# A change to a kernel

A Trainium2 kernel in raw Bass. Each change is traced through the code before it is run; then its result is given, and at the end why.

## The inputs

From the reference program:

~~~python
kernel_name = 'mk_conv_preact_d2_conv_nchw512_r2_0f2770'
~~~

The reference program's inputs, by name, type and shape:

~~~text
x: float32 [2, 256, 32, 32]
L0_conv_norm_w: float32 [256]
L0_conv_norm_b: float32 [256]
L0_conv_in_proj_w: float32 [1024, 256]
L0_conv_conv_w: float32 [512, 1, 4]
L0_conv_conv_b: float32 [512]
L0_conv_x_proj_w: float32 [48, 512]
L0_conv_dt_proj_w: float32 [512, 16]
L0_conv_dt_proj_b: float32 [512]
L0_conv_A_log: float32 [512, 16]
L0_conv_D: float32 [512]
L0_conv_out_proj_w: float32 [256, 512]
L1_conv_qkv_w: float32 [768, 256]
L1_conv_dw_w: float32 [768, 1, 5, 5]
L1_conv_pw_w: float32 [96, 8, 8]
L1_conv_proj_w: float32 [256, 512]
L1_conv_bn_gamma: float32 [256]
L1_conv_bn_beta: float32 [256]
L1_conv_bn_mean: float32 [256]
L1_conv_bn_var: float32 [256]
~~~

## The kernel

This version passes the check below. Parts that the changes do not touch are left out, as marked.

~~~python
from contextlib import ExitStack
import concourse.bass as bass
from concourse import mybir
ALU = mybir.AluOpType
ACT = mybir.ActivationFunctionType
F32 = mybir.dt.float32
BF16 = mybir.dt.bfloat16
P = 128
B = 2
C = 256
CT = C // P
HW = 32
L = HW * HW
HALF = 512
DI = 512
DT_ = DI // P
NS = 16
R = 16
XD = R + 2 * NS
KC = 4
OCT = P // NS
GT = P // OCT
NG = B * DT_
PARTS = 3
QC = 3 * C
QT = QC // P
HD = 8
PAD = 2
PW = HW + 2 * PAD
TAPS = 25
PE_TAPS = 7
DV_TAPS = TAPS - PE_TAPS
BLK = L // P
ORDER = (2, 3, 4, 5, 0, 1)
CAP = 2.0
LOG_A_CAP = 20.0
CLAMP = 10.0
EPS = 1e-5
EPS_ATT = 1e-15
def mamba_attention_kernel(nc, a, out):
    with ExitStack() as ctx:
        def sb(name, shape, dt=F32):
            return ctx.enter_context(nc.sbuf_tensor(name, shape, dt))
        def sem(name):
            return ctx.enter_context(nc.semaphore(name))
        X = sb("X", [P, B, CT, L])[:, :, :, :]
        arena = sb("arena", [P, 20480])
        mid = sb("mid", [P, 20480])
        def view(t, at, *shape):
            n = 1
            for s in shape:
                n *= s
            names = "abcd"[:len(shape)]
            pat = f"p ({' '.join(names)}) -> p {' '.join(names)}"
            return t[:, at:at + n].rearrange(pat, **dict(zip(names, shape)))
        XG = view(arena, 0, B, CT, L)
        SQ = view(arena, 4096, B, CT, L)
        RS = view(arena, 8192, B, L)
        XIN = view(arena, 10240, 2, L + KC)
        CA = view(arena, 12296, 2, L)
        XDB = view(arena, 17408, B, L)
        DTF = view(arena, 0, 2, L)
        VV = view(arena, 2048, 2, L)
        DXF = view(arena, 4096, 2, L)
        DTR, DXR = arena[:, 6144:7168], arena[:, 7168:8192]
        dt_parts = arena[:, 8192:12288].bitcast(BF16).rearrange("p (r i l) -> p r i l", r=2, i=PARTS + 1)
        dx_parts = arena[:, 12288:15360].bitcast(BF16).rearrange("p (r i l) -> p r i l", r=2, i=PARTS)
        HT = arena[:, 15360:16384].bitcast(BF16).rearrange("p (r l) -> p r l", r=2)
        UM1 = arena[:, 19456:20480]
        def high(t):
            return t.bitcast(BF16).rearrange("p (l h) -> p l h", h=2)[:, :, 1]
        H = view(arena, 0, 4, L)
        G = view(arena, 4096, 8, L)
        stack = arena[:, 12288:20480].bitcast(BF16).rearrange("p (s k q l) -> p s k q l", s=2, k=2, q=4)
        XC = view(mid, 0, NG, L)
        SZ = view(mid, 8192, NG, L)
        BR = view(mid, 16384, B, L)
        CR = view(mid, 18432, B, L)
        PADB = arena[:, 0:B * QT * PW * PW].rearrange("p (b t y x) -> p b t y x", b=B, t=QT, y=PW)
        WT = view(arena, 15552, 2, PE_TAPS, P)
        ACC = view(arena, 18432, 2, HW, HW)
        XG2 = view(mid, 0, B, CT, L)
        QR = (view(mid, 4096, 4, L), view(mid, 0, 4, L))
        KT = view(mid, 8192, BLK, 4, P)
        VT = view(mid, 12288, BLK, 4, P + 1)
        TMP = view(mid, 16416, 2, L)
        DEN = mid[:, 18464:18464 + HALF]
        VKS = view(mid, 18976, 4, 2, P)
        WIN = sb("WIN", [P, CT, 2 * DI])
        LNB = WIN[:, :, :]
        WQ = WIN[:, :, 0:QC]
        WOUT = sb("WOUT", [P, DT_, C])
        WPR = sb("WPR", [P, 4, C])
        XPW = sb("XPW", [P, DT_, XD])
        DTW = sb("DTW", [P, DI])
        cst = sb("cst", [P, 6, P])
        GRP8, ONES, IDENT, REPB, REPC, MASK = (cst[:, i, :] for i in range(6))
        SELR = sb("SELR", [P, 4, 32])
        SELB = sb("SELB", [P, 4, P], BF16)
        SELX = X.rearrange("p b t l -> p (b t l)").bitcast(BF16).rearrange("p (g q j n) -> p g q j n", g=DT_, q=4, j=4)
        ALR = SZ[96:P].rearrange("p e l -> p (e l)").rearrange("p (o j n) -> p o j n", o=DT_ * 4, j=4)
        AC = sb("AC", [P, DI // OCT])
        COLS = sb("COLS", [P, 40])
        NW, NB = COLS[:, 0:2], COLS[:, 2:4]
        CW = COLS[:, 4:20].rearrange("p (t k) -> p t k", k=KC)
        CB, DTB, DD = COLS[:, 20:24], COLS[:, 24:28], COLS[:, 28:32]
        BNG, BNB, BNM, BNV = (COLS[:, 32 + 2 * i:34 + 2 * i] for i in range(4))
        DW = sb("DW", [P, QT, TAPS])
        PWN = sb("PWN", [P, QT, HD])
        PWB = sb("PWB", [P, QT, P])
        ST = sb("ST", [P, 4, 2, 6])
        MV = sb("MV", [P, 4, 2])
        GM = sb("GM", [P, 4])
        GV = sb("GV", [P, 4])
        GR = sb("GR", [P, 4])
        EPSC = sb("EPSC", [P, 1])
        EPSA = sb("EPSA", [P, 1])
        INV = sb("INV", [P, 2])
        SHF = sb("SHF", [P, 2])
        KS = sb("KS", [P, 4])
        PS = ctx.enter_context(nc.psum_tensor("PS", [P, 8, HALF], F32))
        def pair(k):
            return PS[:, 2 * k:2 * k + 2, :].rearrange("p a b -> p (a b)")
        def bank(k, c):
            return PS[:, 2 * k + c, :]
        dt_scratch = nc.dram_tensor("dt_parts", (NG, PARTS + 1, P, L), BF16, kind="Internal").ap()
        dx_scratch = nc.dram_tensor("dx_parts", (NG, PARTS, P, L), BF16, kind="Internal").ap()
        names = """ld_x ld_c ld_w0 ld_w1 eps_set pad_set
            gn_stat gn_self gn_mu_ps gn_dev gn_v gn_var_ps gn_ln gn_rstd gn_out
# ... lines 130 to 134 left out
            bc_dt bc_dx da_rd u_rd scan_rd g_rd red_ps y_add y_rd
            op_ps op_rd x1_rd
            pwb_rd pad_zero bn_ln bn_self bn_rd qkv_ps pad_rd q_rd tr_ps kv_rd one_set
            wt_rd acc_self acc_rd cv_ps cv_rd tmp_rd vk_ps ks_rd vks_rd nd_ps den_ln den_rd att_set o_rd pr_ps pr_rd st_out""".split()
        S = {n: sem(n) for n in names}
        dt_st = [S[f"dt_st{r}"] for r in range(2)]
        dx_st = [S[f"dx_st{r}"] for r in range(2)]
        stk_ld = [S["stk_ld0"], S["stk_ld1"]]
        TILE_PS = 1
        block = ctx.enter_context(nc.Block())
        n_w0 = 0
        def between(n, c):
            steps = {(1, 0): [("to_pixels", 4)], (2, 0): [("to_pixels", 5)], (3, 0): [("to_pixels", 6)],
                     (4, 0): [("to_pixels", 7)], (4, 1): [("states", 0)],
                     (5, 0): [("attend", 0)], (5, 1): [("attend", 1), ("to_pixels", 8)],
                     (6, 0): [("attend", 2), ("to_pixels", 9)], (6, 1): [("attend", 3), ("to_pixels", 10)],
                     (7, 0): [("attend", 4), ("to_pixels", 11)], (7, 1): [("attend", 5), ("to_pixels", 12)],
                     (8, 0): [("attend", 6)], (8, 1): [("attend", 7), ("to_pixels", 13)],
                     (9, 0): [("project", 0)], (9, 1): [("project", 1), ("to_pixels", 14)],
                     (10, 0): [("project", 2), ("to_pixels", 15)], (10, 1): [("project", 3), ("states", 1)],
                     (11, 0): [("attend", 8), ("attend", 9)],
                     (11, 1): [("attend", u) for u in range(10, 16)] + [("project", p) for p in range(4, 8)]}
            return steps.get((n, c), [])
        @block.sync
        def _(sp):
            for b in range(B):
                sp.dma_start(X[:, b], a["x"][b].rearrange("(t p) l -> p t l", p=P)).then_inc(S["ld_x"], 16)
            sp.dma_start(ALR, a["alogr"].rearrange("(z c) n -> z (c n)", z=1).broadcast_to([32, DI * NS])
                         .rearrange("p (o j n) -> p o j n", o=DT_ * 4, j=4)).then_inc(S["ld_alr"], 16)
            sp.dma_start(WIN[:, :, :], a["win"].rearrange("(t p) n -> p t n", p=P)).then_inc(S["ld_w0"], 16)
            sp.dma_start(XPW[:, :, :], a["xpw"].rearrange("(t p) n -> p t n", p=P)).then_inc(S["ld_w0"], 16)
            sp.wait_ge(S["pad_set"], 2)
            sp.dma_start(DTW[0:R, :], a["dtw"]).then_inc(S["ld_w0"], 16)
            sp.dma_start(AC[:, :], a["alog"]).then_inc(S["ld_w0"], 16)
            sp.dma_start(WOUT[:, :, :], a["wout"].rearrange("(t p) n -> p t n", p=P)).then_inc(S["ld_w0"], 16)
            sp.dma_start(WPR[:, :, :], a["wpr"].rearrange("(t p) n -> p t n", p=P)).then_inc(S["ld_w0"], 16)
            sp.dma_start(DW[:, :, :], a["dw"].rearrange("(t p) n -> p t n", p=P)).then_inc(S["ld_w0"], 16)
            sp.dma_start(PWN[:, :, :], a["pw"].rearrange("(t p) n -> p t n", p=P)).then_inc(S["ld_w0"], 16)
            sp.wait_ge(S["gn_out"], 4)
            for o in range(DT_ * 4):
                sp.dma_start(SELX[0:96, o // 4, o % 4], a["selb"][0:96]).then_inc(S["ld_sel"], 16)
            for e in range(NG):
                for part in ("hic_rd", "mid_rd", "dt_lo"):
                    sp.wait_ge(S[part], e + 1)
                sp.dma_start(dt_scratch[e].rearrange("i p l -> p i l"), dt_parts[:, e % 2]).then_inc(dt_st[e % 2], 16)
                for part in ("dxhi_rd", "dxmid_rd", "dx_lo"):
                    sp.wait_ge(S[part], e + 1)
                sp.dma_start(dx_scratch[e].rearrange("i p l -> p i l"), dx_parts[:, e % 2]).then_inc(dx_st[e % 2], 16)
            for r in range(2):
                sp.wait_ge(dt_st[r], 16 * NG // 2)
                sp.wait_ge(dx_st[r], 16 * NG // 2)
            sp.wait_ge(S["stk_zero"], 1)
            def load_stack(e, s, n):
                for k, scratch in enumerate((dt_scratch, dx_scratch)):
                    for i in range(PARTS + 1 - k):
                        sp.dma_start(stack[32 * i:32 * i + 32, s, k],
                                     scratch[e, i].rearrange("(q c) l -> c q l", c=32)).then_inc(stk_ld[s], 16)
            load_stack(0, 0, 0)
            load_stack(1, 1, 0)
            with sp.Fori(1, NG // 2) as n:
                for s in range(2):
                    sp.wait_ge(S["bc_dt"], 16 * (2 * n + s) - 16)
                    load_stack(2 * n + s, s, n)
            sp.wait_ge(S["dt_rd"], NG)
            sp.dma_start(WQ, a["wq"].rearrange("(t p) n -> p t n", p=P)).then_inc(S["ld_w1"], 16)
            sp.wait_ge(S["bc_dt"], GT * NG)
            for b in range(B):
                sp.dma_start(X[:, b], a["x"][b].rearrange("(t p) l -> p t l", p=P)).then_inc(S["ld_x1"], 16)
            for b in range(B):
                for m in range(CT):
                    sp.wait_ge(S["pr_rd"], 4 * b + 2 * m + 2)
                    sp.dma_start(out[b, m * P:(m + 1) * P, :], X[:, b, m]).then_inc(S["st_out"], 16)
            sp.wait_ge(S["st_out"], 16 * B * CT)
        @block.gpsimd
        def _(pool):
# ... lines 210 to 259 left out
            def mult_c(it, b, first):
                for t in range(GT):
                    pool.wait_ge(S["scan_rd"], GT * it + t + 1)
                    if not first or t >= 8:
                        pool.wait_ge(S["red_ps"], 4 * it + t // 4 - 1)
                    pool.tensor_tensor(G[:, t % 8], H[:, t % 4], CR[:, b], ALU.mult).then_inc(S["g_rd"], 1)
                    if t == 9 and not first:
                        gate(it - 1)
            def gate(it):
                pool.wait_ge(S["y_add"], it + 1)
                pool.wait_ge(S["sz_rd"], NG)
                pool.tensor_tensor(XC[:, it], XC[:, it], SZ[:, it], ALU.mult).then_inc(S["y_rd"], 1)
            pool.wait_ge(S["crep_rd"], B)
            pool.wait_ge(S["stk_zero"], 1)
# ... lines 274 to 280 left out
            for edge in (slice(0, PAD), slice(PAD + HW, PW)):
                pool.memset(images[:, :, edge, :], 0.0).then_inc(S["pad_zero"], 1)
                pool.memset(images[:, :, PAD:PAD + HW, edge], 0.0).then_inc(S["pad_zero"], 1)
            pool.wait_ge(S["op_ps"], B * CT)
            pool.memset(VT[:, :, :, P:P + 1], 1.0).then_inc(S["one_set"], 1)
            pool.wait_ge(S["red_ps"], 4 * NG)
            for n in range(B * QT):
                if n >= 2:
                    pool.wait_ge(S["cv_ps"], n - 1)
                t = ORDER[n % QT]
                pool.tensor_tensor(WT[:, n % 2], PWB[:, t:t + 1, :].broadcast_to([P, PE_TAPS, P]),
                                   DW[:, t, 0:PE_TAPS].unsqueeze(2).broadcast_to([P, PE_TAPS, P]), ALU.mult).then_inc(S["wt_rd"], 1)
        @block.scalar
        def _(act):
            act.dma_start(cst[:, :, :], a["cst"]).then_inc(S["ld_c"], 16)
            act.dma_start(SELR[:, :, :], a["selr"]).then_inc(S["ld_c"], 16)
# ... lines 297 to 299 left out
            def group_rstd(ph):
                act.wait_ge(S["gn_var_ps"], ph + 1)
                act.activation(GR[:, :], PS[:, 1, 0:4], ACT.Ln, bias=EPSC[:, :]).then_inc(S["gn_ln"], 1)
                act.wait_ge(S["gn_ln"], ph + 1)
                act.activation(GR[:, :], GR[:, :], ACT.Exp, scale=-0.5).then_inc(S["gn_rstd"], 1)
            def pixel_rstd(ph):
                for b in range(B):
                    n = B * ph + b
                    for t in range(CT):
                        act.wait_ge(S["ln_cent"], CT * n + t + 1)
                        act.activation(SQ[:, b, t], XG[:, b, t], ACT.Square).then_inc(S["ln_sq"], 1)
                    act.wait_ge(S["ln_var_ps"], n + 1)
                    act.activation(RS[:, b], pair(2 + b), ACT.Ln, bias=EPSC[:, :]).then_inc(S["ln_lnv"], 1)
                    act.wait_ge(S["ln_lnv"], n + 1)
                    act.activation(RS[:, b], RS[:, b], ACT.Exp, scale=-0.5).then_inc(S["ln_rstd"], 1)
            group_rstd(0)
            act.wait_ge(S["ld_w0"], 128)
            act.activation(AC[:, :], AC[:, :], ACT.Exp).then_inc(S["a_exp"], 1)
            pixel_rstd(0)
            def silu_xc(e):
                act.wait_ge(S["conv_out"], e + 1)
                act.activation(XC[:, e], CA[:, e % 2], ACT.Silu, bias=CB[:, e % DT_:e % DT_ + 1]).then_inc(S["xc_rd"], 1)
            act.wait_ge(S["pad_set"], 2)
            for b in range(B):
# ... lines 324 to 346 left out
            for i in range(NG + 1):
                if i < NG:
# ... lines 349 to 358 left out
                    act.wait_ge(S["sp_exp"], i + 1)
                    act.activation(LNB[:, i % 2], DTF[:, i % 2], ACT.Ln, bias=1.0).then_inc(S["sp_ln"], 1)
                if i >= 1:
                    e = i - 1
                    if e >= 2:
                        act.wait_ge(S["hic_rd"], e - 1)
                    act.wait_ge(S["dt_rd"], e + 1)
                    act.activation(HT[:, e % 2], high(DTF[:, e % 2]), ACT.Copy).then_inc(S["hi_rd"], 1)
                    if e >= 2:
                        act.wait_ge(dt_st[e % 2], 16 * (e // 2))
                        act.wait_ge(dx_st[e % 2], 16 * (e // 2))
                    act.wait_ge(S["dt_r"], e + 1)
                    act.activation(dt_parts[:, e % 2, 1], high(DTR), ACT.Copy).then_inc(S["mid_rd"], 1)
                    act.wait_ge(S["dx_rd"], e + 1)
                    act.activation(dx_parts[:, e % 2, 0], high(DXF[:, e % 2]), ACT.Copy).then_inc(S["dxhi_rd"], 1)
                    act.wait_ge(S["dx_r"], e + 1)
                    act.activation(dx_parts[:, e % 2, 1], high(DXR), ACT.Copy).then_inc(S["dxmid_rd"], 1)
            act.wait_ge(S["a_rd"], 1)
            with act.Fori(0, NG) as it:
                g = it & (DT_ - 1)
                for t in range(GT):
                    act.wait_ge(S["bc_dt"], GT * it + t + 1)
                    octave = GT * g + 4 * (t % 4) + t // 4
                    act.activation(pair(t % 2), pair(t % 2), ACT.Exp, scale=AC[:, bass.ds(octave, 1)]).then_inc(S["da_rd"], 1)
            pixel_rstd(1)
            group_rstd(1)
            act.activation(INV[:, :], BNV, ACT.Ln, bias=EPSC[:, :]).then_inc(S["bn_ln"], 1)
            act.wait_ge(S["bn_ln"], 1)
            act.activation(INV[:, :], INV[:, :], ACT.Exp, scale=-0.5).then_inc(S["bn_ln"], 1)
            def copy_kv(i, src):
                if i >= 2:
                    act.wait_ge(S["tr_ps"], i - 1)
                act.activation(TMP[:, i % 2], src, ACT.Copy).then_inc(S["tmp_rd"], 1)
            def copy_kv_qkv(i):
                b, j = divmod(i, 8)
                act.wait_ge(S["pad_rd"], QT * b + j + 1)
                if i >= 2:
                    act.wait_ge(S["tr_ps"], i - 1)
                act.activation(TMP[:, i % 2].rearrange("p (y x) -> p y x", x=HW), PADB[:, b, 2 + j, PAD:PAD + HW, PAD:PAD + HW],
                               ACT.Copy).then_inc(S["tmp_rd"], 1)
            def evac_kv(i):
                b, w = divmod(i, 8)
                act.wait_ge(S["tr_ps"], i + 1)
                path, j = divmod(w, 4)
                src = pair(3).rearrange("p (k c) -> p k c", c=P)
                if w == 0 and b:
                    act.wait_ge(S["vk_ps"], 4 * b)
                if j < 2:
                    act.activation(KT[:, :, 2 * path + j, :], src, ACT.Relu).then_inc(S["kv_rd"], 1)
                else:
                    act.activation(VT[:, :, 2 * path + j - 2, 0:P], src, ACT.Copy).then_inc(S["kv_rd"], 1)
            def reciprocal(u):
                act.wait_ge(S["nd_ps"], 2 * u + 2)
                if u:
                    act.wait_ge(S["o_rd"], u)
                act.activation(DEN, PS[:, 5, :], ACT.Ln, bias=EPSA[:, :]).then_inc(S["den_ln"], 1)
                act.wait_ge(S["den_ln"], u + 1)
                act.activation(DEN, DEN, ACT.Exp, scale=-1.0).then_inc(S["den_rd"], 1)
            def act_between(n, c):
                for what, i in between(n, c):
                    if what == "to_pixels":
                        evac_kv(i)
                        if i == 7:
                            copy_kv_qkv(8)
                            copy_kv_qkv(9)
                        elif i in (8, 9):
                            copy_kv_qkv(i + 2)
                    elif what == "attend":
                        reciprocal(i)
            act.wait_ge(S["one_set"], 1)
            act.wait_ge(S["pad_zero"], 4)
            for k in range(B * QT):
                b, j = divmod(k, QT)
                act.wait_ge(S["qkv_ps"], k + 1)
                act.activation(PADB[:, b, ORDER[j], PAD:PAD + HW, PAD:PAD + HW],
                               pair(k % 3).rearrange("p (y x) -> p y x", x=HW), ACT.Copy).then_inc(S["pad_rd"], 1)
                if k in (1, 2, 3):
                    copy_kv_qkv(k - 1)
                    if k >= 2:
# ... lines 438 to 441 left out
                elif k == 5:
                    evac_kv(3)
            act.wait_ge(S["pad_rd"], B * QT)
            for b in range(B):
                for t in range(2):
                    act.activation(QR[b][:, t].rearrange("p (y x) -> p y x", x=HW), PADB[:, b, t, PAD:PAD + HW, PAD:PAD + HW],
                                   ACT.Relu).then_inc(S["q_rd"], 1)
            for n in range(B * QT):
                b, j = divmod(n, QT)
                act_between(n, 0)
                act.wait_ge(S["cv_ps"], n + 1)
                if j < 4:
                    copy_kv(8 * b + 4 + j, pair(n % 2))
                else:
                    act.activation(QR[b][:, 2 + ORDER[j]], pair(n % 2), ACT.Relu).then_inc(S["cv_rd"], 1)
                act_between(n, 1)
        @block.tensor
        def _(pe):
            pe.wait_ge(S["ld_c"], 64)
            def group_stats(ph):
                pe.wait_ge(S["gn_stat"], 4 * (ph + 1))
                pe.matmul(PS[:, 0, 0:4], GRP8, MV[:, :, 0], start=True, stop=True).then_inc(S["gn_mu_ps"], 1)
                pe.wait_ge(S["gn_v"], ph + 1)
                pe.matmul(PS[:, 1, 0:4], GRP8, GV[:, :], start=True, stop=True).then_inc(S["gn_var_ps"], 1)
            def pixel_stats(ph, ready, count):
                for b in range(B):
                    pe.wait_ge(ready, count * (b + 1))
                    for c in range(2):
                        for t in range(CT):
                            mm = pe.matmul(bank(b, c), ONES, XG[:, b, t, c * HALF:(c + 1) * HALF], start=(t == 0), stop=(t == CT - 1))
                    mm.then_inc(S["ln_mu_ps"], 1)
                for b in range(B):
                    pe.wait_ge(S["ln_sq"], CT * (B * ph + b + 1))
                    for c in range(2):
                        for t in range(CT):
                            mm = pe.matmul(bank(2 + b, c), ONES, SQ[:, b, t, c * HALF:(c + 1) * HALF], start=(t == 0), stop=(t == CT - 1))
                    mm.then_inc(S["ln_var_ps"], 1)
            group_stats(0)
            pe.wait_ge(S["gn_rstd"], 1)
# ... lines 481 to 537 left out
            def state_sum(it, k, c, first):
                if c == 0:
                    pe.wait_ge(S["g_rd"], GT * it + 4 * k + 4)
                if k == 0 and c == 0 and not first:
                    pe.wait_ge(S["y_add"], it)
                for q in range(4):
                    mm = pe.matmul(bank(3, c)[32 * q:32 * q + 32, :], SELR[:, k, :], G[:, (4 * k + q) % 8, c * HALF:(c + 1) * HALF],
                                   start=(k == 0), stop=(k == 3))
                if c:
                    mm.then_inc(S["red_ps"], 1)
            def group(it, s, first):
                g = 0 if first else it & (DT_ - 1)
                for t in range(GT):
                    spread(it, g, s, t, first)
                    if t in (2, 3):
                        if not first:
                            state_sum(it - 1, 3, t - 2, False)
                    elif t % 4 >= 2:
                        state_sum(it, t // 4 - 1, t % 4 - 2, first)
# ... lines 557 to 565 left out
            for b in range(B):
                pe.wait_ge(S["y_rd"], DT_ * (b + 1))
                for m in range(CT):
# ... lines 569 to 573 left out
                    for c in range(2):
                        for t in range(DT_):
                            mm = pe.matmul(bank(k, c), WOUT[:, t, m * P:(m + 1) * P], XC[:, DT_ * b + t, c * HALF:(c + 1) * HALF], start=(t == 0), stop=(t == DT_ - 1))
                    mm.then_inc(S["op_ps"], 1)
            pe.wait_ge(S["op_rd"], B * CT)
            pixel_stats(1, S["op_rd"], CT)
# ... lines 580 to 582 left out
            pe.wait_ge(S["gn_rstd"], 2)
            pe.wait_ge(S["ld_w1"], 16)
            def to_pixels(i):
                pe.wait_ge(S["tmp_rd"], i + 1)
                if i >= 1:
                    pe.wait_ge(S["kv_rd"], i)
                if i == 8:
                    pe.wait_ge(S["vks_rd"], 8)
                    pe.wait_ge(S["ks_rd"], 4)
                for j in range(BLK):
                    mm = pe.transpose(bank(3, j // 4)[:, (j % 4) * P:(j % 4 + 1) * P], TMP[:, i % 2, j * P:(j + 1) * P], IDENT)
                mm.then_inc(S["tr_ps"], 1)
            def states(b):
                pe.wait_ge(S["kv_rd"], 8 * (b + 1))
                for w in range(4):
                    if w >= 2:
                        pe.wait_ge(S["vks_rd"], 8 * b + 2 * w - 2)
                        pe.wait_ge(S["ks_rd"], 4 * b + w - 1)
                    for j in range(BLK):
                        mm = pe.matmul(bank(3, w % 2)[:, 0:P + 1], KT[:, j, w, :], VT[:, j, w, :], start=(j == 0), stop=(j == BLK - 1))
                    mm.then_inc(S["vk_ps"], 1)
            def attend(u):
                b, i = divmod(u, 8)
                w, c = divmod(i, 2)
                pe.wait_ge(S["vks_rd"], 8 * b + 2 * w + 2)
                if w < 2:
                    pe.wait_ge(S["q_rd"], 2 * b + w + 1)
                else:
                    pe.wait_ge(S["cv_rd"], 2 * b + w - 1)
                if i == 0 and b:
                    pe.wait_ge(S["pr_rd"], 4 * b)
                if u:
                    pe.wait_ge(S["o_rd"], u)
                for k in range(2):
                    pe.matmul(PS[:, 4 + k, :], VKS[:, w, k, :], QR[b][:, w, c * HALF:(c + 1) * HALF], start=True, stop=True).then_inc(S["nd_ps"], 1)
            def project(p):
                b, i = divmod(p, 4)
                m, c = divmod(i, 2)
                if i == 0:
                    pe.wait_ge(S["o_rd"], 8 * (b + 1))
                if i >= 2:
                    pe.wait_ge(S["pr_rd"], p - 1)
                for w in range(4):
                    mm = pe.matmul(PS[:, 4 + c, :], WPR[:, w, m * P:(m + 1) * P], QR[b][:, w, c * HALF:(c + 1) * HALF], start=(w == 0), stop=(w == 3))
                mm.then_inc(S["pr_ps"], 1)
            pe_steps = {"to_pixels": to_pixels, "states": states, "attend": attend, "project": project}
            for k in range(B * QT):
                b, j = divmod(k, QT)
                t = ORDER[j]
                if j == 0:
                    pe.wait_ge(S["gn_out"], 4 + CT * (b + 1))
                if k >= 3:
                    pe.wait_ge(S["pad_rd"], k - 2)
                for c in range(2):
                    for u in range(CT):
                        mm = pe.matmul(bank(k % 3, c), WQ[:, u, t * P:(t + 1) * P], XG2[:, b, u, c * HALF:(c + 1) * HALF], start=(u == 0), stop=(u == CT - 1))
                mm.then_inc(S["qkv_ps"], 1)
                if 2 <= k <= 5:
                    to_pixels(k - 2)
            pe.wait_ge(S["pad_rd"], B * QT)
            for n in range(B * QT):
                b, j = divmod(n, QT)
                t = ORDER[j]
                pe.wait_ge(S["wt_rd"], n + 1)
                if n >= 2:
                    pb, pj = divmod(n - 2, QT)
                    if pj < 4:
                        pe.wait_ge(S["tmp_rd"], 8 * pb + 4 + pj + 1)
                    else:
                        pe.wait_ge(S["cv_rd"], 2 * pb + pj - 3)
                for c in range(2):
                    for k in range(PE_TAPS):
                        dy, dx = divmod(k, 5)
                        pe.matmul(bank(n % 2, c), WT[:, n % 2, k, :],
                                  PADB[:, b, t, dy + 16 * c:dy + 16 * c + 16, dx:dx + HW], start=(k == 0), stop=False)
                    pe.wait_ge(S["acc_rd"], n + 1)
                    mm = pe.matmul(bank(n % 2, c), PWB[:, t, :], ACC[:, n % 2, 16 * c:16 * c + 16, :], start=False, stop=True)
                    if c:
                        mm.then_inc(S["cv_ps"], 1)
                    for what, i in between(n, c):
                        pe_steps[what](i)
        @block.vector
        def _(dve):
            def group_norm(ph, dst):
                for i in range(4):
# ... lines 668 to 671 left out
                    for c in range(2):
                        dve.bn_stats(ST[:, i, c, :], X[:, b, t, c * HALF:(c + 1) * HALF]).then_inc(S["gn_self"], 1)
                    dve.wait_ge(S["gn_self"], 14 * ph + 2 * i + 2)
                    dve.bn_aggr(MV[:, i, :], ST[:, i, :, :]).then_inc(S["gn_stat"], 1)
                dve.wait_ge(S["gn_mu_ps"], ph + 1)
                dve.tensor_copy(GM[:, :], PS[:, 0, 0:4]).then_inc(S["gn_self"], 1)
                dve.wait_ge(S["gn_self"], 14 * ph + 9)
                dve.tensor_tensor(GV[:, :], MV[:, :, 0], GM[:, :], ALU.subtract).then_inc(S["gn_dev"], 1)
                dve.wait_ge(S["gn_dev"], ph + 1)
                dve.tensor_tensor(GV[:, :], GV[:, :], GV[:, :], ALU.mult).then_inc(S["gn_self"], 1)
                dve.wait_ge(S["gn_self"], 14 * ph + 10)
                dve.tensor_tensor(GV[:, :], GV[:, :], MV[:, :, 1], ALU.add).then_inc(S["gn_v"], 1)
                dve.wait_ge(S["gn_rstd"], ph + 1)
                for i in range(4):
# ... lines 686 to 768 left out
            def take_u(it, b, t, first):
                dve.wait_ge(S["bc_dx"], GT * it + t + 1)
                if not first or t >= 4:
                    dve.wait_ge(S["g_rd"], GT * it + t - 3)
                dve.tensor_tensor(H[:, t % 4], pair(2), BR[:, b], ALU.mult).then_inc(S["u_rd"], 1)
            def scan(it, t):
                dve.wait_ge(S["da_rd"], GT * it + t + 1)
                dve.wait_ge(S["u_rd"], GT * it + t + 1)
                dve.tensor_tensor_scan(H[:, t % 4], pair(t % 2), H[:, t % 4], 0.0, ALU.mult, ALU.add).then_inc(S["scan_rd"], 1)
            def add_skip(it, g):
                dve.wait_ge(S["red_ps"], 4 * it + 4)
                dve.scalar_tensor_tensor(out=XC[:, it], in0=XC[:, it], scalar=DD[:, bass.ds(g, 1)], in1=pair(3), op0=ALU.mult, op1=ALU.add).then_inc(S["y_add"], 1)
            def group(it, first):
                b = 0 if first else (it >> 2) & 1
                for t in range(GT):
                    take_u(it, b, t, first)
                    if t:
                        scan(it, t - 1)
                    elif not first:
                        scan(it - 1, GT - 1)
                    if t == 5 and not first:
                        add_skip(it - 1, (it - 1) & (DT_ - 1))
# ... lines 791 to 797 left out
            for k in range(B * CT):
                dve.wait_ge(S["op_ps"], k + 1)
                dve.tensor_scalar(XG[:, k // CT, k % CT], pair(k), CLAMP, -CLAMP, ALU.min, ALU.max).then_inc(S["op_rd"], 1)
            pixel_norm(1)
            dve.wait_ge(S["x1_rd"], B * CT)
            group_norm(1, XG2)
            dve.wait_ge(S["bn_ln"], 2)
            dve.tensor_tensor(INV[:, :], INV[:, :], BNG, ALU.mult).then_inc(S["bn_self"], 1)
            dve.wait_ge(S["bn_self"], 1)
            dve.tensor_tensor(SHF[:, :], BNM, INV[:, :], ALU.mult).then_inc(S["bn_self"], 1)
            dve.wait_ge(S["bn_self"], 2)
            dve.tensor_tensor(SHF[:, :], BNB, SHF[:, :], ALU.subtract).then_inc(S["bn_rd"], 1)
            dve.wait_ge(S["bn_rd"], 1)
            def take_states(b):
                for w in range(4):
                    i = 4 * b + w
                    dve.wait_ge(S["vk_ps"], i + 1)
                    if b:
                        dve.wait_ge(S["nd_ps"], 16 * b)
                    dve.tensor_copy(KS[:, w:w + 1], bank(3, w % 2)[:, P:P + 1]).then_inc(S["ks_rd"], 1)
                    dve.tensor_tensor(VKS[:, w, 0, :], bank(3, w % 2)[:, 0:P], MASK, ALU.mult).then_inc(S["vks_rd"], 1)
                    dve.wait_ge(S["ks_rd"], i + 1)
                    dve.tensor_scalar(VKS[:, w, 1, :], MASK, KS[:, w:w + 1], None, ALU.mult).then_inc(S["vks_rd"], 1)
            def divide(u):
                b, i = divmod(u, 8)
                w, c = divmod(i, 2)
                dve.wait_ge(S["nd_ps"], 2 * u + 2)
                dve.wait_ge(S["den_rd"], u + 1)
                dve.tensor_tensor(QR[b][:, w, c * HALF:(c + 1) * HALF], PS[:, 4, :], DEN, ALU.mult).then_inc(S["o_rd"], 1)
            def add_projected(p):
                b, i = divmod(p, 4)
                m, c = divmod(i, 2)
                half = X[:, b, m, c * HALF:(c + 1) * HALF]
                dve.wait_ge(S["pr_ps"], p + 1)
                dve.scalar_tensor_tensor(out=half, in0=PS[:, 4 + c, :], scalar=INV[:, m:m + 1], in1=half, op0=ALU.mult, op1=ALU.add).then_inc(S["pr_rd"], 1)
            def dve_between(n, c):
                for what, i in between(n, c):
                    if what == "states":
                        take_states(i)
                    elif what == "attend":
                        divide(i)
                    elif what == "project":
                        add_projected(i)
            for n in range(B * QT):
                b, j = divmod(n, QT)
                t = ORDER[j]
                dve.wait_ge(S["pad_rd"], n + 1)
                if n >= 2:
                    dve.wait_ge(S["cv_ps"], n - 1)
                for i in range(DV_TAPS):
                    dy, dx = divmod(PE_TAPS + i, 5)
                    win, w = PADB[:, b, t, dy:dy + HW, dx:dx + HW], DW[:, t, PE_TAPS + i:PE_TAPS + i + 1]
                    if i == 0:
                        ins = dve.tensor_scalar(ACC[:, n % 2], win, w, None, ALU.mult)
                    else:
                        dve.wait_ge(S["acc_self"], (DV_TAPS - 1) * n + i)
                        ins = dve.scalar_tensor_tensor(out=ACC[:, n % 2], in0=win, scalar=w, in1=ACC[:, n % 2], op0=ALU.mult, op1=ALU.add)
                    ins.then_inc(S["acc_rd"] if i == DV_TAPS - 1 else S["acc_self"], 1)
                    if n and i in (DV_TAPS // 3, DV_TAPS - 2):
                        dve_between(n - 1, 0 if i == DV_TAPS // 3 else 1)
                    if n < B * CT and i == 3:
                        k = divmod(n, CT)
                        dve.tensor_scalar(X[:, k[0], k[1]], X[:, k[0], k[1]], SHF[:, k[1]:k[1] + 1], None, ALU.add).then_inc(S["bn_rd"], 1)
            dve.wait_ge(S["bn_rd"], 1 + B * CT)
            for c in range(2):
# ... lines 863 to 883 left out
def kernel(**inputs):
# ... lines 885 to 908 left out
    for name, t in laid.items():
        t = _np.ascontiguousarray(t)
        arrays[f"in_{name}"] = t
        args[name] = nc.dram_tensor(f"in_{name}", t.shape, _mybir.dt.from_np(t.dtype), kind="ExternalInput").ap()
    out = nc.dram_tensor("out_0", (B, C, L), F32, kind="ExternalOutput").ap()
# ... lines 914 to 917 left out
~~~

## The check

Each version is built for the chip and then run in the instruction-level simulator with its race detector on. The run must end, and the outputs must be finite and agree with the reference within bounds. A version can fail by a data race, a semaphore race, a deadlock, NaN or inf, wrong values, a read of memory that it has not written, or a refusal by the build. The simulator fills memory that was never written with NaN and refuses most reads of bytes that still belong to an earlier tile.

## Change 1, to the kernel above

~~~diff
--- before.py
+++ after.py
@@ -28,8 +28,9 @@
 PAD = 2
 PW = HW + 2 * PAD
 TAPS = 25
-PE_TAPS = 7
-DV_TAPS = TAPS - PE_TAPS
+PE_TAPS = 6
+POOL_TAPS = 5
+DV_TAPS = TAPS - PE_TAPS - POOL_TAPS
 BLK = L // P
 ORDER = (2, 3, 4, 5, 0, 1)
 CAP = 2.0
@@ -79,20 +80,24 @@
         PADB = arena[:, 0:B * QT * PW * PW].rearrange("p (b t y x) -> p b t y x", b=B, t=QT, y=PW)
         WT = view(arena, 15552, 2, PE_TAPS, P)
         ACC = view(arena, 18432, 2, HW, HW)
+        SUM1 = view(arena, 17408, HW, HW)
         XG2 = view(mid, 0, B, CT, L)
         QR = (view(mid, 4096, 4, L), view(mid, 0, 4, L))
         KT = view(mid, 8192, BLK, 4, P)
         VT = view(mid, 12288, BLK, 4, P + 1)
         TMP = view(mid, 16416, 2, L)
-        DEN = mid[:, 18464:18464 + HALF]
-        VKS = view(mid, 18976, 4, 2, P)
+        PROD = view(mid, 18464, HW, HW)
+        DEN0 = mid[:, 19488:19488 + HALF]
         WIN = sb("WIN", [P, CT, 2 * DI])
         LNB = WIN[:, :, :]
         WQ = WIN[:, :, 0:QC]
-        WOUT = sb("WOUT", [P, DT_, C])
+        WOUT = sb("WOUT", [P, DT_, C])[:, :, :]
         WPR = sb("WPR", [P, 4, C])
         XPW = sb("XPW", [P, DT_, XD])
+        SUM0 = WOUT.rearrange("p t c -> p (t c)").rearrange("p (y x) -> p y x", x=HW)
+        PSUMS = (SUM0, SUM1)
         DTW = sb("DTW", [P, DI])
+        VKS = [t.rearrange("p (i c) -> p i c", c=P) for t in (WIN[:, 0, QC:], WIN[:, 1, QC:], DTW[:, 0:2 * P], DTW[:, 2 * P:])]
         cst = sb("cst", [P, 6, P])
         GRP8, ONES, IDENT, REPB, REPC, MASK = (cst[:, i, :] for i in range(6))
         SELR = sb("SELR", [P, 4, 32])
@@ -123,6 +128,14 @@
             return PS[:, 2 * k:2 * k + 2, :].rearrange("p a b -> p (a b)")
         def bank(k, c):
             return PS[:, 2 * k + c, :]
+        def den_slot(u):
+            return DEN0 if u < 8 else TMP[:, u % 2, 0:HALF]
+        def attend_pair(u):
+            return 1 if u >= 8 and u % 2 else 2
+        def tap(b, t, k, c=None):
+            dy, dx = divmod(k, 5)
+            y, rows = (dy, HW) if c is None else (dy + HW // 2 * c, HW // 2)
+            return PADB[:, b, t, y:y + rows, dx:dx + HW]
         dt_scratch = nc.dram_tensor("dt_parts", (NG, PARTS + 1, P, L), BF16, kind="Internal").ap()
         dx_scratch = nc.dram_tensor("dx_parts", (NG, PARTS, P, L), BF16, kind="Internal").ap()
         names = """ld_x ld_c ld_w0 ld_w1 eps_set pad_set
@@ -135,7 +148,7 @@
             bc_dt bc_dx da_rd u_rd scan_rd g_rd red_ps y_add y_rd
             op_ps op_rd x1_rd
             pwb_rd pad_zero bn_ln bn_self bn_rd qkv_ps pad_rd q_rd tr_ps kv_rd one_set
-            wt_rd acc_self acc_rd cv_ps cv_rd tmp_rd vk_ps ks_rd vks_rd nd_ps den_ln den_rd att_set o_rd pr_ps pr_rd st_out""".split()
+            wt_rd pool_first pool_prod pool_add acc_self acc_rd cv_ps cv_rd tmp_rd vk_ps ks_rd vks_rd nd_ps den_ln den_rd att_set o_rd pr_ps pr_rd st_out""".split()
         S = {n: sem(n) for n in names}
         dt_st = [S[f"dt_st{r}"] for r in range(2)]
         dx_st = [S[f"dx_st{r}"] for r in range(2)]
@@ -284,12 +297,33 @@
             pool.wait_ge(S["op_ps"], B * CT)
             pool.memset(VT[:, :, :, P:P + 1], 1.0).then_inc(S["one_set"], 1)
             pool.wait_ge(S["red_ps"], 4 * NG)
-            for n in range(B * QT):
+            def tap_weights(n):
                 if n >= 2:
-                    pool.wait_ge(S["cv_ps"], n - 1)
+                    pool.wait_ge(S["cv_ps"], 2 * n - 2)
                 t = ORDER[n % QT]
                 pool.tensor_tensor(WT[:, n % 2], PWB[:, t:t + 1, :].broadcast_to([P, PE_TAPS, P]),
                                    DW[:, t, 0:PE_TAPS].unsqueeze(2).broadcast_to([P, PE_TAPS, P]), ALU.mult).then_inc(S["wt_rd"], 1)
+            tap_weights(0)
+            tap_weights(1)
+            for n in range(B * QT):
+                b, t = n // QT, ORDER[n % QT]
+                pool.wait_ge(S["pad_rd"], n + 1)
+                if n >= 2:
+                    pool.wait_ge(S["acc_self"], (DV_TAPS - 1) * (n - 2) + 1)
+                for i in range(POOL_TAPS):
+                    done = (POOL_TAPS - 1) * n + i
+                    win, w = tap(b, t, PE_TAPS + i), DW[:, t, PE_TAPS + i:PE_TAPS + i + 1]
+                    if i == 0:
+                        pool.tensor_scalar(PSUMS[n % 2], win, w, 0.0, ALU.mult, ALU.add).then_inc(S["pool_first"], 1)
+                        continue
+                    if done - 1 >= 1:
+                        pool.wait_ge(S["pool_add"], done - 1)
+                    pool.tensor_scalar(PROD, win, w, 0.0, ALU.mult, ALU.add).then_inc(S["pool_prod"], 1)
+                    pool.wait_ge(S["pool_prod"], done)
+                    pool.wait_ge(S["pool_first"], n + 1)
+                    pool.tensor_tensor(PSUMS[n % 2], PSUMS[n % 2], PROD, ALU.add).then_inc(S["pool_add"], 1)
+                if n >= 2:
+                    tap_weights(n)
         @block.scalar
         def _(act):
             act.dma_start(cst[:, :, :], a["cst"]).then_inc(S["ld_c"], 16)
@@ -385,17 +419,13 @@
             act.activation(INV[:, :], BNV, ACT.Ln, bias=EPSC[:, :]).then_inc(S["bn_ln"], 1)
             act.wait_ge(S["bn_ln"], 1)
             act.activation(INV[:, :], INV[:, :], ACT.Exp, scale=-0.5).then_inc(S["bn_ln"], 1)
-            def copy_kv(i, src):
-                if i >= 2:
-                    act.wait_ge(S["tr_ps"], i - 1)
-                act.activation(TMP[:, i % 2], src, ACT.Copy).then_inc(S["tmp_rd"], 1)
             def copy_kv_qkv(i):
                 b, j = divmod(i, 8)
                 act.wait_ge(S["pad_rd"], QT * b + j + 1)
                 if i >= 2:
                     act.wait_ge(S["tr_ps"], i - 1)
                 act.activation(TMP[:, i % 2].rearrange("p (y x) -> p y x", x=HW), PADB[:, b, 2 + j, PAD:PAD + HW, PAD:PAD + HW],
-                               ACT.Copy).then_inc(S["tmp_rd"], 1)
+                               ACT.Copy).then_inc(S["tmp_rd"], 2)
             def evac_kv(i):
                 b, w = divmod(i, 8)
                 act.wait_ge(S["tr_ps"], i + 1)
@@ -409,11 +439,15 @@
                     act.activation(VT[:, :, 2 * path + j - 2, 0:P], src, ACT.Copy).then_inc(S["kv_rd"], 1)
             def reciprocal(u):
                 act.wait_ge(S["nd_ps"], 2 * u + 2)
-                if u:
+                if 1 <= u < 8:
                     act.wait_ge(S["o_rd"], u)
-                act.activation(DEN, PS[:, 5, :], ACT.Ln, bias=EPSA[:, :]).then_inc(S["den_ln"], 1)
+                elif u >= 10:
+                    act.wait_ge(S["o_rd"], u - 1)
+                elif u >= 8:
+                    act.wait_ge(S["tr_ps"], 8 * B)
+                act.activation(den_slot(u), bank(attend_pair(u), 1), ACT.Ln, bias=EPSA[:, :]).then_inc(S["den_ln"], 1)
                 act.wait_ge(S["den_ln"], u + 1)
-                act.activation(DEN, DEN, ACT.Exp, scale=-1.0).then_inc(S["den_rd"], 1)
+                act.activation(den_slot(u), den_slot(u), ACT.Exp, scale=-1.0).then_inc(S["den_rd"], 1)
             def act_between(n, c):
                 for what, i in between(n, c):
                     if what == "to_pixels":
@@ -431,7 +465,7 @@
                 b, j = divmod(k, QT)
                 act.wait_ge(S["qkv_ps"], k + 1)
                 act.activation(PADB[:, b, ORDER[j], PAD:PAD + HW, PAD:PAD + HW],
-                               pair(k % 3).rearrange("p (y x) -> p y x", x=HW), ACT.Copy).then_inc(S["pad_rd"], 1)
+                               pair(k % 2 * 2).rearrange("p (y x) -> p y x", x=HW), ACT.Copy).then_inc(S["pad_rd"], 1)
                 if k in (1, 2, 3):
                     copy_kv_qkv(k - 1)
                     if k >= 2:
@@ -448,13 +482,16 @@
                                    ACT.Relu).then_inc(S["q_rd"], 1)
             for n in range(B * QT):
                 b, j = divmod(n, QT)
-                act_between(n, 0)
-                act.wait_ge(S["cv_ps"], n + 1)
-                if j < 4:
-                    copy_kv(8 * b + 4 + j, pair(n % 2))
-                else:
-                    act.activation(QR[b][:, 2 + ORDER[j]], pair(n % 2), ACT.Relu).then_inc(S["cv_rd"], 1)
-                act_between(n, 1)
+                for c in range(2):
+                    act.wait_ge(S["cv_ps"], 2 * n + c + 1)
+                    half = slice(c * HALF, (c + 1) * HALF)
+                    if j < 4:
+                        i = 8 * b + 4 + j
+                        act.wait_ge(S["tr_ps"], i - 1)
+                        act.activation(TMP[:, i % 2, half], bank(0, c), ACT.Copy).then_inc(S["tmp_rd"], 1)
+                    else:
+                        act.activation(QR[b][:, 2 + ORDER[j], half], bank(0, c), ACT.Relu).then_inc(S["cv_rd"], 1)
+                    act_between(n, c)
         @block.tensor
         def _(pe):
             pe.wait_ge(S["ld_c"], 64)
@@ -583,7 +620,7 @@
             pe.wait_ge(S["gn_rstd"], 2)
             pe.wait_ge(S["ld_w1"], 16)
             def to_pixels(i):
-                pe.wait_ge(S["tmp_rd"], i + 1)
+                pe.wait_ge(S["tmp_rd"], 2 * i + 2)
                 if i >= 1:
                     pe.wait_ge(S["kv_rd"], i)
                 if i == 8:
@@ -608,22 +645,24 @@
                 if w < 2:
                     pe.wait_ge(S["q_rd"], 2 * b + w + 1)
                 else:
-                    pe.wait_ge(S["cv_rd"], 2 * b + w - 1)
+                    pe.wait_ge(S["cv_rd"], 2 * (2 * b + w - 2) + c + 1)
                 if i == 0 and b:
                     pe.wait_ge(S["pr_rd"], 4 * b)
-                if u:
+                if 1 <= u < 8:
                     pe.wait_ge(S["o_rd"], u)
+                elif u >= 10:
+                    pe.wait_ge(S["o_rd"], u - 1)
                 for k in range(2):
-                    pe.matmul(PS[:, 4 + k, :], VKS[:, w, k, :], QR[b][:, w, c * HALF:(c + 1) * HALF], start=True, stop=True).then_inc(S["nd_ps"], 1)
+                    pe.matmul(bank(attend_pair(u), k), VKS[w][:, k, :], QR[b][:, w, c * HALF:(c + 1) * HALF], start=True, stop=True).then_inc(S["nd_ps"], 1)
             def project(p):
                 b, i = divmod(p, 4)
                 m, c = divmod(i, 2)
                 if i == 0:
                     pe.wait_ge(S["o_rd"], 8 * (b + 1))
-                if i >= 2:
+                if i >= 2 and b == 0:
                     pe.wait_ge(S["pr_rd"], p - 1)
                 for w in range(4):
-                    mm = pe.matmul(PS[:, 4 + c, :], WPR[:, w, m * P:(m + 1) * P], QR[b][:, w, c * HALF:(c + 1) * HALF], start=(w == 0), stop=(w == 3))
+                    mm = pe.matmul(bank(2 - m * b, c), WPR[:, w, m * P:(m + 1) * P], QR[b][:, w, c * HALF:(c + 1) * HALF], start=(w == 0), stop=(w == 3))
                 mm.then_inc(S["pr_ps"], 1)
             pe_steps = {"to_pixels": to_pixels, "states": states, "attend": attend, "project": project}
             for k in range(B * QT):
@@ -631,11 +670,11 @@
                 t = ORDER[j]
                 if j == 0:
                     pe.wait_ge(S["gn_out"], 4 + CT * (b + 1))
-                if k >= 3:
-                    pe.wait_ge(S["pad_rd"], k - 2)
+                if k >= 2:
+                    pe.wait_ge(S["pad_rd"], k - 1)
                 for c in range(2):
                     for u in range(CT):
-                        mm = pe.matmul(bank(k % 3, c), WQ[:, u, t * P:(t + 1) * P], XG2[:, b, u, c * HALF:(c + 1) * HALF], start=(u == 0), stop=(u == CT - 1))
+                        mm = pe.matmul(bank(k % 2 * 2, c), WQ[:, u, t * P:(t + 1) * P], XG2[:, b, u, c * HALF:(c + 1) * HALF], start=(u == 0), stop=(u == CT - 1))
                 mm.then_inc(S["qkv_ps"], 1)
                 if 2 <= k <= 5:
                     to_pixels(k - 2)
@@ -644,21 +683,17 @@
                 b, j = divmod(n, QT)
                 t = ORDER[j]
                 pe.wait_ge(S["wt_rd"], n + 1)
-                if n >= 2:
-                    pb, pj = divmod(n - 2, QT)
-                    if pj < 4:
-                        pe.wait_ge(S["tmp_rd"], 8 * pb + 4 + pj + 1)
-                    else:
-                        pe.wait_ge(S["cv_rd"], 2 * pb + pj - 3)
                 for c in range(2):
+                    if n:
+                        pb, pj = divmod(n - 1, QT)
+                        if pj < 4:
+                            pe.wait_ge(S["tmp_rd"], 2 * (8 * pb + 4 + pj) + c + 1)
+                        else:
+                            pe.wait_ge(S["cv_rd"], 2 * (2 * pb + pj - 4) + c + 1)
                     for k in range(PE_TAPS):
-                        dy, dx = divmod(k, 5)
-                        pe.matmul(bank(n % 2, c), WT[:, n % 2, k, :],
-                                  PADB[:, b, t, dy + 16 * c:dy + 16 * c + 16, dx:dx + HW], start=(k == 0), stop=False)
+                        pe.matmul(bank(0, c), WT[:, n % 2, k, :], tap(b, t, k, c), start=(k == 0), stop=False)
                     pe.wait_ge(S["acc_rd"], n + 1)
-                    mm = pe.matmul(bank(n % 2, c), PWB[:, t, :], ACC[:, n % 2, 16 * c:16 * c + 16, :], start=False, stop=True)
-                    if c:
-                        mm.then_inc(S["cv_ps"], 1)
+                    pe.matmul(bank(0, c), PWB[:, t, :], ACC[:, n % 2, 16 * c:16 * c + 16, :], start=False, stop=True).then_inc(S["cv_ps"], 1)
                     for what, i in between(n, c):
                         pe_steps[what](i)
         @block.vector
@@ -815,21 +850,21 @@
                     if b:
                         dve.wait_ge(S["nd_ps"], 16 * b)
                     dve.tensor_copy(KS[:, w:w + 1], bank(3, w % 2)[:, P:P + 1]).then_inc(S["ks_rd"], 1)
-                    dve.tensor_tensor(VKS[:, w, 0, :], bank(3, w % 2)[:, 0:P], MASK, ALU.mult).then_inc(S["vks_rd"], 1)
+                    dve.tensor_tensor(VKS[w][:, 0, :], bank(3, w % 2)[:, 0:P], MASK, ALU.mult).then_inc(S["vks_rd"], 1)
                     dve.wait_ge(S["ks_rd"], i + 1)
-                    dve.tensor_scalar(VKS[:, w, 1, :], MASK, KS[:, w:w + 1], None, ALU.mult).then_inc(S["vks_rd"], 1)
+                    dve.tensor_scalar(VKS[w][:, 1, :], MASK, KS[:, w:w + 1], None, ALU.mult).then_inc(S["vks_rd"], 1)
             def divide(u):
                 b, i = divmod(u, 8)
                 w, c = divmod(i, 2)
                 dve.wait_ge(S["nd_ps"], 2 * u + 2)
                 dve.wait_ge(S["den_rd"], u + 1)
-                dve.tensor_tensor(QR[b][:, w, c * HALF:(c + 1) * HALF], PS[:, 4, :], DEN, ALU.mult).then_inc(S["o_rd"], 1)
+                dve.tensor_tensor(QR[b][:, w, c * HALF:(c + 1) * HALF], bank(attend_pair(u), 0), den_slot(u), ALU.mult).then_inc(S["o_rd"], 1)
             def add_projected(p):
                 b, i = divmod(p, 4)
                 m, c = divmod(i, 2)
                 half = X[:, b, m, c * HALF:(c + 1) * HALF]
                 dve.wait_ge(S["pr_ps"], p + 1)
-                dve.scalar_tensor_tensor(out=half, in0=PS[:, 4 + c, :], scalar=INV[:, m:m + 1], in1=half, op0=ALU.mult, op1=ALU.add).then_inc(S["pr_rd"], 1)
+                dve.scalar_tensor_tensor(out=half, in0=bank(2 - m * b, c), scalar=INV[:, m:m + 1], in1=half, op0=ALU.mult, op1=ALU.add).then_inc(S["pr_rd"], 1)
             def dve_between(n, c):
                 for what, i in between(n, c):
                     if what == "states":
@@ -842,16 +877,19 @@
                 b, j = divmod(n, QT)
                 t = ORDER[j]
                 dve.wait_ge(S["pad_rd"], n + 1)
-                if n >= 2:
-                    dve.wait_ge(S["cv_ps"], n - 1)
                 for i in range(DV_TAPS):
-                    dy, dx = divmod(PE_TAPS + i, 5)
-                    win, w = PADB[:, b, t, dy:dy + HW, dx:dx + HW], DW[:, t, PE_TAPS + i:PE_TAPS + i + 1]
+                    k = PE_TAPS + POOL_TAPS + i
+                    partial = pair(1).rearrange("p (y x) -> p y x", x=HW)
                     if i == 0:
-                        ins = dve.tensor_scalar(ACC[:, n % 2], win, w, None, ALU.mult)
+                        dve.wait_ge(S["pool_add"], (POOL_TAPS - 1) * (n + 1))
+                        if n:
+                            dve.wait_ge(S["acc_rd"], n)
                     else:
                         dve.wait_ge(S["acc_self"], (DV_TAPS - 1) * n + i)
-                        ins = dve.scalar_tensor_tensor(out=ACC[:, n % 2], in0=win, scalar=w, in1=ACC[:, n % 2], op0=ALU.mult, op1=ALU.add)
+                    if i == DV_TAPS - 1 and n >= 2:
+                        dve.wait_ge(S["cv_ps"], 2 * n - 2)
+                    ins = dve.scalar_tensor_tensor(out=ACC[:, n % 2] if i == DV_TAPS - 1 else partial, in0=tap(b, t, k), scalar=DW[:, t, k:k + 1],
+                                                   in1=partial if i else PSUMS[n % 2], op0=ALU.mult, op1=ALU.add)
                     ins.then_inc(S["acc_rd"] if i == DV_TAPS - 1 else S["acc_self"], 1)
                     if n and i in (DV_TAPS // 3, DV_TAPS - 2):
                         dve_between(n - 1, 0 if i == DV_TAPS // 3 else 1)
~~~

### Trace

1. Hunks in order.
 - Constants: `PE_TAPS` 7→6, new `POOL_TAPS` 5, `DV_TAPS` 18→14.
 - Buffers: `SUM1` in arena, `PROD` and `DEN0` in mid, `SUM0` over `WOUT`, `VKS` moved to the tails of `WIN` and to `DTW`. WT shrinks with `PE_TAPS`.
 - Helpers: `den_slot`, `attend_pair` (pair 1 or 2), `tap`.
 - Semaphores: `pool_first`, `pool_prod`, `pool_add`.
 - Pool: `tap_weights` is split out, and five taps are summed per n.
 - ACT: `copy_kv` is removed, `tmp_rd` rises by 2 in `copy_kv_qkv`, `reciprocal` has new waits, qkv uses `pair(k % 2 * 2)`, and the conv evacuation goes by halves. `act_between(n, 0)` moves from before the conv evacuation to after its first half.
 - PE: new thresholds in `to_pixels`, `attend` and `project`, conv only in pair 0, `cv_ps` rises twice per n.
 - DVE: VKS list, divide and project banks, partial sums in pair 1, ACC written only at the last tap.
 - `between` is unchanged.

2. Space and overlap. PADB takes 2·6·36·36 = 15552 elements. WT runs 15552 to 15552+1536 = 17088, SUM1 17408–18432, ACC 18432–20480. In mid, VT ends at 12288+4128 = 16416, TMP at 18464, PROD at 19488, DEN0 at 20000, inside 20480. `WOUT` holds 4·256 = 1024 columns, which fits 32×32. `WIN[:, 0, QC:]` is 1024−768 = 256 columns, as is each half of DTW. The layout fits with no overlap among these live views.

3. Does Pool overwrite WOUT while the output projection still reads it? Pool passes `pool.wait_ge(S["op_ps"], B * CT)` first, and `op_ps` rises on the last matmul of each of the four outputs. PE completes matmuls in program order, so this is ordered. SUM1 is written after `pad_rd` 1, which follows the phase that used the old arena contents.

4. Pool's own chain. n=0: i=0 writes SUM0. i=1 has done=1, skips the `pool_add` wait, writes PROD, waits `pool_prod` 1 and `pool_first` 1, then adds. n=1, i=1: done=5, waits `pool_add` 4, so the last reader of PROD is finished. n=11, i=4: done=48, and `pool_add` ends at 48, equal to DVE's `(POOL_TAPS - 1) * (n + 1)`. Slot reuse at n=2 waits `acc_self` 13·0+1 = 1, which is DVE's first tap reading SUM0. The waits between dependent Pool instructions are present.

5. WT and ACC reuse. `tap_weights(n)` waits `cv_ps` 2n−2, all halves through conv n−2. DVE's last tap at n waits the same number before writing ACC. At n=2 that is 2, both halves of conv 0. These counts agree.

6. Bank use by DVE partials. Pair 1 is free of qkv, which now uses pairs 0 and 2. Between n and n+1 DVE waits `acc_rd` n before tap 0 rewrites pair 1. `attend(9)` writes pair 1 from slot (11, 0), after PE has passed `acc_rd` 12, the last partial read. No bank clash is found. Operands of the new DVE op are SBUF window plus one PSUM or SBUF tensor, so at most one PSUM tensor input.

7. Conv half waits on PE. n=1, c=0: n−1=0, `tmp_rd` 2·4+0+1 = 9. The copies 0 to 3 give 8 and the first half of copy 4 gives 9. n=5: n−1=4, `cv_rd` 2·0+c+1. n=6, c=1: pj=5, `cv_rd` 2·1+1+1 = 4. The numbers match the halves. Lines 438 to 441 are left out, and presumably hold the rest of the early copies and evacuations.

8. Now the moved ACT call. Old order at each n: `act_between(n, 0)`, wait `cv_ps`, copy, `act_between(n, 1)`. New order at c=0: wait `cv_ps` 2n+1, then for j<4 `act.wait_ge(S["tr_ps"], i - 1)`, copy, then `act_between(n, 0)`. Question: does any `tr_ps` threshold depend on the evacuation or reciprocal that has moved behind it?

9. First trips. n=0: i=4 waits `tr_ps` 3, met by transposes 0–2 in the qkv phase. n=1: i=5 waits 4, met by `to_pixels(3)` at k=5. n=2: i=6 waits 5, and `to_pixels(4)` is in slot (1, 0), needing `kv_rd` 4. n=3: i=7 waits 6, and `to_pixels(5)` in slot (2, 0) needs `kv_rd` 5, from `evac_kv(4)` in ACT slot (1, 0). All are met.

10. n=4 and n=5 take the `cv_rd` branch, with no `tr_ps` wait before the copy. Slot (4, 0) runs `evac_kv(7)`, then copies 8 and 9. Slot (5, 1) runs `reciprocal(1)`, `evac_kv(8)` and copy 10. After ACT finishes n=5: evacuations 0–8, so `kv_rd` = 9; reciprocals 0 and 1, so `den_rd` = 2.

11. Middle trip n=6: b=1, j=0, i = 8+4+0 = 12. ACT at c=0 waits `cv_ps` 13, then `tr_ps` 11. Eleven needs `to_pixels(10)`, which `between` places at (6, 1). PE at slot (6, 0) runs `attend(2)` and `to_pixels(9)`: `kv_rd` 9 is met and `tr_ps` becomes 10. PE then finishes conv 6, c=1, whose `cv_rd` 4 is met, and reaches slot (6, 1).

12. Slot (6, 1) begins with `attend(3)`, which has `pe.wait_ge(S["o_rd"], u)`, u=3. The third increment comes from `divide(2)`, which waits `den_rd` 3. That comes from `reciprocal(2)` in ACT slot (6, 0), now behind the `tr_ps` 11 wait. Even past it, `to_pixels(10)` waits `kv_rd` 10, and the tenth increment is `evac_kv(9)`, also in ACT slot (6, 0). So ACT waits for PE and PE waits for ACT by two routes.

13. Could a hidden line raise these counts? The omitted ACT lines sit in the k≤4 part of the qkv loop, and `evac_kv(9)` and `reciprocal(2)` are called from slot (6, 0) of `between`. `evac_kv(9)` itself waits `tr_ps` 10, which PE cannot reach until slot (6, 0), so no early call can supply it. In the old order ACT ran slot (6, 0) before the copy, and `tr_ps` 11 could follow. The cycle holds on every schedule.

14. Remaining places. `reciprocal` for u=8, 9 waits `tr_ps` 16 before using TMP, since the last transpose is then done; for u≥10 it waits `o_rd` u−1, the divide of u−2. `project` for b=1 uses pair 2 for m=0 and pair 1 for m=1. Its i=0 waits `o_rd` 16, so both pairs are drained. Nothing here fails sooner.

15. Weighing. The new Pool chain, the bank moves and the overlays close on quoted waits. The circular wait at n=6 between ACT (`tr_ps` 11) and PE (`o_rd` 3, then `kv_rd` 10) does not depend on timing, and no earlier race was found in the printed lines. The forecast is that the run stops there in a deadlock.

Verdict before the run: it deadlocks (chance of passing: 3 in 100).

### Result

The version deadlocked.

~~~text
DeadlockException: Deadlock detected!
simulate(): machine quiescent with 24 timeline(s) still parked — deadlock:
  core 0 I-1554: parked on SemWait { wait: SyncWait { sync_type: semaphore, id: 190, ant_name: Some("tr_ps"), wait_mode: sem_ge_imm, wait_value: Some(11), wait_reg: None }, receive_overhead_ns: 8 }
  core 0 I-261: parked on SemWait { wait: SyncWait { sync_type: semaphore, id: 211, ant_name: Some("pr_rd"), wait_mode: sem_ge_imm, wait_value: Some(2), wait_reg: None }, receive_overhead_ns: 0 }
  core 0 I-3080: parked on SemWait { wait: SyncWait { sync_type: semaphore, id: 209, ant_name: Some("o_rd"), wait_mode: sem_ge_imm, wait_value: Some(3), wait_reg: None }, receive_overhead_ns: 29 }
  core 0 I-4296: parked on SemWait { wait: SyncWait { sync_type: semaphore, id: 207, ant_name: Some("den_rd"), wait_mode: sem_ge_imm, wait_value: Some(3), wait_reg: None }, receive_overhead_ns: 7 }
[cut]
~~~

## Trying a fix

Steps 11 and 12 found it: I-1554 is ACT's `tr_ps` 11, I-3080 is PE's `o_rd` 3 in `attend(3)`, I-4296 is DVE's `den_rd` 3. The `pr_rd` wait follows; the message is cut. Slot 0 must run again before the first half's copy.

~~~diff
--- before.py
+++ after.py
@@ -484,4 +484,6 @@
                 b, j = divmod(n, QT)
                 for c in range(2):
+                    if c == 0:
+                        act_between(n, 0)
                     act.wait_ge(S["cv_ps"], 2 * n + c + 1)
                     half = slice(c * HALF, (c + 1) * HALF)
@@ -492,5 +494,5 @@
                     else:
                         act.activation(QR[b][:, 2 + ORDER[j], half], bank(0, c), ACT.Relu).then_inc(S["cv_rd"], 1)
-                    act_between(n, c)
+                act_between(n, 1)
         @block.tensor
         def _(pe):
~~~

At n=6, `reciprocal(2)`, `evac_kv(9)` and copy 11 now precede the `tr_ps` 11 wait, so `den_rd` 3, `o_rd` 3 and `kv_rd` 10 can follow. Copy 11 also precedes copy 12, keeping `tmp_rd` at 24 before the wait for 25. PE's slot 0 of conv n needs only evacuations of earlier convs, so no new cycle appears through n=11. The remaining risk is a race first reached after n=6, or the hidden DVE tail. Chance of passing: 88 in 100.

The patched version passed the check.

The pass confirms that slot 0 ahead of the first half's copy breaks the cycle; it was not run on a chip. The patch cures the fault, giving up an early first-half copy on slot-0 trips. "Slot 0 must run again" is too strong: moving `between` entries could also serve. "needs only evacuations of earlier convs" is false: `attend(2)` in slot (6, 0) also waits for `o_rd` 2.

## Why change 1 failed

In-order streams never advance when each waits, directly or through another engine, for an increment that stands behind the other's blocked wait; this comes from the code and the message. In the passing kernel the same table and threshold were safe because `act_between(n, 0)` ran before the copy. The Trainium skill's page on debugging hangs names unsatisfiable semaphore waits as a cause of hangs, so a chip would hang as well (not run).

The trace in hindsight. The forecast was right, and steps 11 and 12 decided it. Step 10's counts, `kv_rd` 9 and `den_rd` 2 after n=5, recount correctly. Step 6 has one index wrong: the wait in iteration n is for `acc_rd` n, so between n and n+1 DVE waits for `acc_rd` n+1, and the ordering it argued still holds. Step 7 guessed at left-out lines with "presumably hold the rest"; step 13 rightly showed that they cannot break the cycle. Its "The omitted ACT lines sit in the k≤4 part of the qkv loop" passes over lines 297 to 299, 324 to 346 and 349 to 358; those stand before `evac_kv` is defined, so the argument holds. Step 15's "the overlays close on quoted waits" is too wide: the trace quotes no wait between the old contents and the first writes of `VKS`, `PROD` and `DEN0`. The patched version's pass supports the Pool chain, bank moves and overlays of steps 2 to 6 and 14, which the patch leaves untouched, in the simulator; it settles nothing about a chip.

To carry over. When a change moves one engine's slot of interleaved work behind a new or existing semaphore wait, trace for each trip whether that wait's increment depends, through the other engines' slots, on work in the slot just moved.
